# Last image of the pursuit: reading Gram cells out of the projected rows on the Vector engine instead of gathering them, with the step counts adjusted

A Trainium2 kernel in raw Bass, reviewed for correctness before it was run.

## The reference

~~~python
import numpy as np
import jax
import jax.numpy as jnp
def _softmax(x, axis=-1):
    return jax.nn.softmax(x, axis=axis)
def _gelu(x):
    return jax.nn.gelu(x, approximate=True)
def _silu(x):
    return jax.nn.silu(x)
def _sigmoid(x):
    return jax.nn.sigmoid(x)
def _layernorm(x, axis=-1, eps=1e-5):
    m = jnp.mean(x, axis=axis, keepdims=True)
    v = jnp.var(x, axis=axis, keepdims=True)
    return (x - m) / jnp.sqrt(v + eps)
def _scatter_add(tgt, idx, src, axis=0):
    return tgt.at[idx].add(src)
def _segment_sum(src, seg, n):
    return jax.ops.segment_sum(src, seg, n)
kernel_name = 'mk_conv_preact_d2_conv_nchw64_a2129e'
def setup_inputs(seed: int = 0):
    np.random.seed(seed)
    _w = jnp.asarray
    def _rec_inputs():
        import jax
        import jax.numpy as jnp
        _gk = jax.random.key(seed)
        x = -0.0003929 + 0.9999 * jax.random.normal(jax.random.fold_in(_gk, 1), (16, 64, 128, 128), jnp.float32)
        return x
    x = _rec_inputs()
    def _L0_conv_setup():
        import jax, jax.numpy as jnp
        import numpy as np
        B, CIN, COUT, H, W, K = (16, 64, 64, 128, 128, 3)
        def _circular_pad(weight, n_h, n_w):
            cout, cin, kh, kw = weight.shape
            ph, pw = (kh // 2, kw // 2)
            w = jnp.flip(weight, axis=(-2, -1))
            w = jnp.pad(w, ((0, 0), (0, 0), (0, n_h - kh), (0, n_w - kw)))
            return jnp.roll(w, shift=(-ph, -pw), axis=(-2, -1))
        key = jax.random.key(seed)
        k1, k2 = jax.random.split(key)
        x = jax.random.normal(k1, (B, CIN, H, W), dtype=jnp.float32)
        weight = jax.random.normal(k2, (COUT, CIN, K, K), dtype=jnp.float32)
        weight = weight * np.float32(np.sqrt(2.0 / (CIN * K * K)))
        return {'x': x, 'weight': weight}
    _L0_conv_all = _L0_conv_setup()
    _L0_conv_in = {k: v for k, v in _L0_conv_all.items() if k in ('weight', )}
    del _L0_conv_all
    def _L1_conv_setup():
        import jax, jax.numpy as jnp
        import numpy as np
        K_MAX = 5
        PATCH = 4
        DIAG_EPS = 1e-05
        EPS = 1e-10
        def batch_omp(X, D):
            M, B = X.shape
            N = D.shape[1]
            G = D.T @ D + DIAG_EPS * jnp.eye(N, dtype=X.dtype)
            h_bar = (D.T @ X).T
            h = h_bar
            x_stack = None
            L = jnp.ones((B, 1, 1), X.dtype)
            I = jnp.zeros((B, 0), jnp.int32)
            mask = jnp.zeros((B, N), bool)
            bidx = jnp.arange(B)
            for k in range(1, K_MAX + 1):
                scores = jnp.abs(h * (~mask).astype(h.dtype))
                index = jnp.argmax(scores, axis=1).astype(jnp.int32)
                mask = mask.at[bidx, index].set(True)
                if k > 1:
                    G_stack = G[I, index[:, None]]
                    w = jax.scipy.linalg.solve_triangular(L, G_stack[..., None], lower=True)[..., 0]
                    w_corner = jnp.sqrt(jnp.clip(1.0 - jnp.sum(w * w, axis=1, keepdims=True), DIAG_EPS))
                    top = jnp.concatenate([L, jnp.zeros((B, k - 1, 1), X.dtype)], axis=2)
                    bot = jnp.concatenate([w, w_corner], axis=1)[:, None, :]
                    L = jnp.concatenate([top, bot], axis=1)
                I = jnp.concatenate([I, index[:, None]], axis=1)
                h_stack = jnp.take_along_axis(h_bar, I, axis=1)[..., None]
                y = jax.scipy.linalg.solve_triangular(L, h_stack, lower=True)
                x_stack = jax.scipy.linalg.solve_triangular(jnp.swapaxes(L, -1, -2), y, lower=False)[..., 0]
                beta = jnp.einsum('bk,bkn->bn', x_stack, G[I])
                h = h_bar - beta
            coeffs = jnp.zeros((B, N), X.dtype).at[bidx[:, None], I].set(x_stack)
            return coeffs.T
        key = jax.random.key(seed)
        k1, k2 = jax.random.split(key)
        z = jax.random.normal(k1, (32, 64, 128, 128), dtype=jnp.float32)
        dictionary = jax.random.normal(k2, (1024, 512), dtype=jnp.float32)
        return {'z': z, 'dictionary': dictionary}
    _L1_conv_all = _L1_conv_setup()
    _L1_conv_in = {k: v for k, v in _L1_conv_all.items() if k in ('dictionary', )}
    del _L1_conv_all
    return {
        "x": x,
        "L0_conv_weight": _L0_conv_in["weight"],
        "L1_conv_dictionary": _L1_conv_in["dictionary"],
    }
def reference(x, L0_conv_weight, L1_conv_dictionary):
    import jax
    import jax.numpy as jnp
    def _L0_conv_ref(x, weight):
        import jax, jax.numpy as jnp
        import numpy as np
        B, CIN, COUT, H, W, K = (16, 64, 64, 128, 128, 3)
        def _circular_pad(weight, n_h, n_w):
            cout, cin, kh, kw = weight.shape
            ph, pw = (kh // 2, kw // 2)
            w = jnp.flip(weight, axis=(-2, -1))
            w = jnp.pad(w, ((0, 0), (0, 0), (0, n_h - kh), (0, n_w - kw)))
            return jnp.roll(w, shift=(-ph, -pw), axis=(-2, -1))
        _, _, n_h, n_w = x.shape
        w_pad = _circular_pad(weight, n_h, n_w)
        x_f = jnp.fft.fft2(x)
        w_f = jnp.fft.fft2(w_pad)
        y_f = jnp.einsum('bihw,oihw->bohw', x_f, w_f)
        y = jnp.real(jnp.fft.ifft2(y_f))
        return y.astype(x.dtype)
    def _L1_conv_ref(z, dictionary):
        import jax, jax.numpy as jnp
        import numpy as np
        K_MAX = 5
        PATCH = 4
        DIAG_EPS = 1e-05
        EPS = 1e-10
        def batch_omp(X, D):
            M, B = X.shape
            N = D.shape[1]
            G = D.T @ D + DIAG_EPS * jnp.eye(N, dtype=X.dtype)
            h_bar = (D.T @ X).T
            h = h_bar
            x_stack = None
            L = jnp.ones((B, 1, 1), X.dtype)
            I = jnp.zeros((B, 0), jnp.int32)
            mask = jnp.zeros((B, N), bool)
            bidx = jnp.arange(B)
            for k in range(1, K_MAX + 1):
                scores = jnp.abs(h * (~mask).astype(h.dtype))
                index = jnp.argmax(scores, axis=1).astype(jnp.int32)
                mask = mask.at[bidx, index].set(True)
                if k > 1:
                    G_stack = G[I, index[:, None]]
                    w = jax.scipy.linalg.solve_triangular(L, G_stack[..., None], lower=True)[..., 0]
                    w_corner = jnp.sqrt(jnp.clip(1.0 - jnp.sum(w * w, axis=1, keepdims=True), DIAG_EPS))
                    top = jnp.concatenate([L, jnp.zeros((B, k - 1, 1), X.dtype)], axis=2)
                    bot = jnp.concatenate([w, w_corner], axis=1)[:, None, :]
                    L = jnp.concatenate([top, bot], axis=1)
                I = jnp.concatenate([I, index[:, None]], axis=1)
                h_stack = jnp.take_along_axis(h_bar, I, axis=1)[..., None]
                y = jax.scipy.linalg.solve_triangular(L, h_stack, lower=True)
                x_stack = jax.scipy.linalg.solve_triangular(jnp.swapaxes(L, -1, -2), y, lower=False)[..., 0]
                beta = jnp.einsum('bk,bkn->bn', x_stack, G[I])
                h = h_bar - beta
            coeffs = jnp.zeros((B, N), X.dtype).at[bidx[:, None], I].set(x_stack)
            return coeffs.T
        D = dictionary / (jnp.linalg.norm(dictionary, axis=0, keepdims=True) + EPS)
        B, C, H, W = z.shape
        p = PATCH
        hb, wb = (H // p, W // p)
        patches = z.reshape(B, C, hb, p, wb, p).transpose(0, 2, 4, 1, 3, 5).reshape(B * hb * wb, C * p * p)
        X = patches.T
        coeffs = batch_omp(X, D)
        X_hat = D @ coeffs
        recon = X_hat.T.reshape(B, hb, wb, C, p, p).transpose(0, 3, 1, 4, 2, 5).reshape(B, C, H, W)
        return recon
    def _gn(v, G=32, eps=1e-5):
        B_, C_, H_, W_ = v.shape
        g = v.reshape(B_, G, C_ // G, H_, W_)
        m = jnp.mean(g, axis=(2, 3, 4), keepdims=True)
        s = jnp.var(g, axis=(2, 3, 4), keepdims=True)
        return ((g - m) / jnp.sqrt(s + eps)).reshape(v.shape)
    def _ln_c(v, eps=1e-6):
        m = jnp.mean(v, axis=1, keepdims=True)
        s = jnp.var(v, axis=1, keepdims=True)
        return (v - m) / jnp.sqrt(s + eps)
    def _ln_t(v, eps=1e-5):
        m = jnp.mean(v, axis=-1, keepdims=True)
        s = jnp.var(v, axis=-1, keepdims=True)
        return (v - m) / jnp.sqrt(s + eps)
    def _to_tokens(v):
        B_, C_, H_, W_ = v.shape
        return v.reshape(B_, C_, H_ * W_).transpose(0, 2, 1)
    def _from_tokens(t, like):
        B_, C_, H_, W_ = like.shape
        return t.transpose(0, 2, 1).reshape(B_, C_, H_, W_)
    x = x + _L0_conv_ref(_gn(x), L0_conv_weight)
    x = x + _L1_conv_ref(_gn(x), L1_conv_dictionary)
    return x
_drawn_inputs = setup_inputs
def setup_inputs(seed=0):
    import zlib
    import numpy as np
    out = dict(_drawn_inputs(seed))
    spreads = {}
    factors = {}
    for name, (base, spread) in spreads.items():
        noise = np.random.default_rng([zlib.crc32(name.encode()), seed]).standard_normal(out[name].shape)
        drawn = base * np.exp(spread * noise) if base else spread * noise
        out[name] = jnp.asarray(drawn.astype(out[name].dtype))
    for name, factor in factors.items():
        out[name] = (out[name] * factor).astype(out[name].dtype)
    return out
~~~

## The kernel before

This version passed the check below.

Parts that the change does not touch are left out, as marked.

~~~python
import numpy as np
import concourse.bass as bass
from concourse import mybir
from contextlib import ExitStack
F32 = mybir.dt.float32
F16 = mybir.dt.float16
BF16 = mybir.dt.bfloat16
U32 = mybir.dt.uint32
ALU = mybir.AluOpType
ACT = mybir.ActivationFunctionType
AX = mybir.AxisListType
P = 128
CIN = 64
W = 128
PAIRS = 64
TAPS = 3
PATCH = 4
DIM = CIN * PATCH * PATCH
ND = DIM // P
ATOMS = 512
NA = ATOMS // P
KMAX = 5
T = 4
GROUPS = 2
TILES = T * GROUPS
TP = PAIRS // TILES
CP = 4
ROUNDS = PAIRS // (2 * CP)
RING = 2
RROWS = 2 * CP + 2
HROWS = PAIRS + 2
COLS = W + 2
SWEEP = 8
CHUNKS = PAIRS // SWEEP
HALF = PAIRS // SWEEP // 2
SUMS = (2 * CHUNKS + 4, 2 * HALF + 4)
PARTS = 5 + HALF
QUARTERS = 4
HEAD_IMAGES = 2
TAIL_IMAGES = 2
CO_RING = 4
QP = PAIRS // QUARTERS
CE_RING = 4
XS_RING = 2
RB_RING = 2
CT_RING = 2
HOT_RING = 4
PHASES = 2
HR = PAIRS // GROUPS // PHASES
HW = ATOMS + 8
GN_EPS = 1e-5
NORM_EPS = 1e-10
DIAG_EPS = 1e-5
MARK = 1e16
GN_STEPS = 5
GN_SUMS = (2, 1)
GN_ROOT = 3
STEPS = KMAX * T
ROWS = T * sum(range(KMAX - 1))
CELLS = T * sum(range(KMAX - 1))
FORWARD = [max(0, 2 * (k - 1)) for k in range(KMAX)]
FACTOR = [1, 5] + [6] * (KMAX - 2)
ALG_OF = [FORWARD[k] + FACTOR[k] for k in range(KMAX)]
ALG = sum(ALG_OF[:KMAX - 1])
SOLVE = ALG_OF[KMAX - 1] + 1 + 2 * (KMAX - 1)
CHUNK_PLAN = {
    0: [0, 1], 1: [2], 3: [3, 4], 4: [5, 6], 5: [7],
}
HEAD = ((2, 0, 0), (2, 0, 1), (2, 0, 2), (2, 1, 0), (2, 0, 3), (2, 1, 1), (2, 0, 4), (2, 1, 2))
UNITS = ((1, 0, 0), (2, 1, 3), (1, 0, 1), (2, 1, 4), (1, 0, 2), (1, 1, 0), (1, 0, 3), (1, 1, 1), (1, 0, 4), (1, 1, 2))
TAIL = ((3, 0, 0), (4, 1, 3), (3, 0, 1), (4, 1, 4), (3, 0, 2), (3, 1, 0), (3, 0, 3), (3, 1, 1), (3, 0, 4), (3, 1, 2),
# ... lines 72 to 74 left out
HEAD_VECTOR_PLAN = {
# ... lines 76 to 78 left out
VECTOR_PLAN = {
# ... lines 80 to 82 left out
TAIL_VECTOR_PLAN = {
# ... lines 84 to 92 left out
HEAD_SCALAR_PLAN = {
# ... lines 94 to 109 left out
SCALAR_PLAN = {
# ... lines 111 to 126 left out
TAIL_SCALAR_PLAN = {
# ... lines 128 to 171 left out
HEAD_ADD_PLAN = {
}
ADD_PLAN = {
    5: [(2, (0, 0))], 6: [(2, (0, 1))], 8: [(2, (1, 0))], 9: [(2, (1, 1))],
}
TAIL_ADD_PLAN = {
# ... lines 178 to 181 left out
ROW_OF = ((0, 1, 2, 3), (4, 5, 2, 3))
KEPT = 6
HEAD_BANKS = (
# ... lines 185 to 188 left out
BANKS = (
# ... lines 190 to 193 left out
TAIL_BANKS = (
# ... lines 195 to 212 left out
def bank_of(img, images, what):
    if img < images and any((HEAD_IMAGES - img, what) in bank for bank in HEAD_BANKS):
        return [(HEAD_IMAGES - img, what) in bank for bank in HEAD_BANKS].index(True)
    if any((images - img, what) in bank for bank in TAIL_BANKS):
        return [(images - img, what) in bank for bank in TAIL_BANKS].index(True)
    return [what in bank for bank in BANKS].index(True)
def at(image, per_image, n):
    return image * per_image + n
def preact_conv_pursuit(nc, x, paired, w_taps, atoms, ident_in, avg_in, out):
    images = x.shape[0]
    gram = nc.dram_tensor("gram_rows", (ATOMS, ATOMS), F32).ap()
    marked = nc.dram_tensor("marked_rows", (ATOMS, ATOMS), F32).ap()
    cells = gram.rearrange("a (b c) -> (a b) c", c=1)
    ctx = ExitStack()
    with ctx:
        def sb(name, shape, dt=F32):
            return ctx.enter_context(nc.sbuf_tensor(name, shape, dt))
        def sem(name):
            return ctx.enter_context(nc.semaphore(name))
# ... lines 232 to 245 left out
        ce = sb("ce", [P, CE_RING, ATOMS])
        hot = sb("hot", [P, HOT_RING, ATOMS], F16)
        ct = sb("ct", [P, CT_RING, NA, T * P])
        count = sb("count", [P, ATOMS], F16)
        ident = sb("ident", [P, P])
        avg = sb("avg", [P, P + 3])
# ... lines 252 to 254 left out
        idx8 = sb("idx8", [P, T, 8], U32)
        which = sb("which", [P, CO_RING, GROUPS, KMAX, T])
        chosen = sb("chosen", [P, GROUPS, T], U32)
        cell = sb("cell", [P, GROUPS, 2, KMAX - 1, T], U32)
# ... lines 259 to 263 left out
        na = sb("na", [P, GROUPS, KMAX, T])
        sq = sb("sq", [P, KMAX, T])
        ss = sb("ss", [P, T])
        dd = sb("dd", [P, T])
        xc = sb("xc", [P, CO_RING, GROUPS, KMAX, T])
        sq_last = sb("sq_last", [P, KMAX - 1, T])
        ss_last = sb("ss_last", [P, T])
        dd_last = sb("dd_last", [P, T])
        tmp = sb("tmp", [P, KMAX, T])
        tmp_last = sb("tmp_last", [P, KMAX, T])
        mv = sb("mv", [P, 2, 5])
# ... lines 275 to 281 left out
        conv_ps = ctx.enter_context(nc.psum_tensor("conv_ps", [P, 2, CP, W], F32))
        gen_ps = [ctx.enter_context(nc.psum_tensor(f"gen_ps{n}", [P, ATOMS], F32)) for n in range(3)]
        ct_ps = ctx.enter_context(nc.psum_tensor("ct_ps", [P, NA, P], F32))
        score = [ctx.enter_context(nc.psum_tensor(f"score{n}", [P, ATOMS], F32)) for n in range(2)]
# ... lines 286 to 303 left out
        h_updated = [sem(f"h_updated{g}") for g in range(GROUPS)]
        score_ready = [sem(f"score_ready{g}") for g in range(GROUPS)]
        top_found = [sem(f"top_found{g}") for g in range(GROUPS)]
        aimed = [sem(f"aimed{g}") for g in range(GROUPS)]
        located = [sem(f"located{g}") for g in range(GROUPS)]
        which_ready = [sem(f"which_ready{g}") for g in range(GROUPS)]
        atom_found = [sem(f"atom_found{g}") for g in range(GROUPS)]
        cell_found = [sem(f"cell_found{g}") for g in range(GROUPS)]
        signed = [sem(f"signed{g}") for g in range(GROUPS)]
        v_loaded = [sem(f"v_loaded{g}") for g in range(GROUPS)]
        v_last = [sem(f"v_last{g}") for g in range(GROUPS)]
        alg_step = [sem(f"alg_step{g}") for g in range(GROUPS)]
        row_step = [sem(f"row_step{g}") for g in range(GROUPS)]
        row_loaded = [[sem(f"row_loaded{g}_{t}") for t in range(T)] for g in range(GROUPS)]
        solve_step = sem("solve_step")
        hot_step = sem("hot_step")
        ce_step = sem("ce_step")
        ce_turned = sem("ce_turned")
        ct_ready = sem("ct_ready")
        recon_done = sem("recon_done")
        recon_out = sem("recon_out")
        atoms_in = sem("atoms_in")
        squared = sem("squared")
        summed = sem("summed")
        rooted = sem("rooted")
        inverse = sem("inverse")
        scaled = sem("scaled")
        gram_done = sem("gram_done")
        gram_copied = sem("gram_copied")
        gram_out = sem("gram_out")
        turned = sem("turned")
        turned_copied = sem("turned_copied")
        LATER = STEPS - T
        ones = h[:, 7, 0:P]
        norm = [h[:, n, 0:ATOMS] for n in range(7)]
        def quarter(q):
            return slice(q * QP, (q + 1) * QP)
        def place(g, ph):
            return quarter(g * PHASES + ph)
        def chunk_in(eng, c, image):
            eng.dma_start(xs[:, c % XS_RING], x[image][:, c * SWEEP:(c + 1) * SWEEP, :]).then_inc(xs_loaded[c % XS_RING], 16)
# ... lines 345 to 347 left out
        def swept(c):
            g, n = divmod(c, ROUNDS // GROUPS)
            return xa[:].rearrange("p (g a h) w -> p g a h w", g=GROUPS, a=PHASES)[:, g, :, CP * n:CP * (n + 1)]
        def statistics(act, i, part):
            n, part = divmod(part, PARTS)
            def step(m, out_, in_, func, accum, **args):
                if m or i > 0:
                    act.wait_ge(x_sums[n], at(i, SUMS[n], m))
                act.activation(out_, in_, func, accum_out=accum, **args).then_inc(x_sums[n], 1)
            def total(c, square):
                if n:
# ... lines 359 to 361 left out
                elif i == 0:
                    if not square and c * SWEEP % QP == 0:
                        act.wait_ge(x_loaded[c * SWEEP // QP], 16)
                    rows = xa[:, c * SWEEP:(c + 1) * SWEEP, :]
                    to = rows
                else:
                    if not square:
                        act.wait_ge(xs_loaded[c % XS_RING],
# ... lines 370 to 374 left out
                elif c == 0:
                    m = 2 * square
                else:
                    m = 2 * c + 1 + square
                if square:
                    step(m, to, rows, ACT.Square, sums[n][:, 1, c:c + 1], bias=minus_shift[n][:, 0:1])
                else:
                    step(m, to, rows, ACT.Identity, sums[n][:, 0, c:c + 1])
            one_of = 1.0 / (PAIRS * W)
            if n == 0 and part < PARTS - 1:
                total(part, 0)
                if part == 0:
# ... lines 387 to 393 left out
                if part == 1:
                    act.wait_ge(x1_ready, at(i, ROUNDS, HALF))
                    step(0, few[n][:, 0:HALF], sums[n][:, 0, 0:HALF], ACT.Identity, minus_shift[n][:, 0:1],
                         scale=-2 * one_of)
            elif part < PARTS - 1:
                total(part - 4 + HALF, 1)
            else:
                step(SUMS[n] - 3, few[n][:], sums[n][:, 0, :], ACT.Identity, mv[:, n, 0:1], scale=one_of)
                step(SUMS[n] - 2, few[n][:], sums[n][:, 1, :], ACT.Identity, shifted[n][:, 0:1], scale=one_of)
                step(SUMS[n] - 1, few[n][:, 0:1], mv[:, n, 0:1], ACT.Square, shifted[n][:, 1:2],
                     bias=minus_shift[n][:, 0:1])
                act.wait_ge(x_sums[n], at(i, SUMS[n], SUMS[n]))
                act.activation(mv[:, n, 1:2], shifted[n][:, 1:2], ACT.Identity, scale=-1.0,
                               bias=shifted[n][:, 0:1]).then_inc(gn_ready[n], 1)
                act.activation(mv[:, n, 2:5], avg[:, P:], ACT.Copy, scale=mv[:, n, 0:1]).then_inc(gn_ready[n], 1)
        def kept(img, g, k, t):
            if img == images - 1 and g == 1 and k == 2:
                return xs[:, t // 2, t % 2 * CP:(t % 2 + 1) * CP, :].rearrange("p r w -> p (r w)")
            if img == images - 1 and g == 1 and k == 3:
                return xh[:].rearrange("p n r w -> p (n r w)")[:, t * ATOMS:(t + 1) * ATOMS]
            return u[:, t, ROW_OF[g][k], :]
        def first_image(sp):
            for q in range(QUARTERS):
                sp.dma_start(xa[:, quarter(q), :], x[0][:, quarter(q), :]).then_inc(x_loaded[q], 16)
        def first_rows(sp):
            for r in range(RING):
                rows_in(sp, r, 0)
        def first_statistics(act):
            for part in range(PARTS):
                statistics(act, 0, part)
        setup(nc, ctx, sem, w_taps, atoms, ident_in, avg_in, dn, taps, tap_sum, ones, count, ident, avg, eps, plus_minus, rd,
              atoms_in, first_image, first_rows, first_statistics)
        block = ctx.enter_context(nc.Block())
# ... lines 427 to 442 left out
                        if i + 1 < images:
                            sp.wait_ge(x_sums[0], at(i + (c >= XS_RING), SUMS[0], 2 * ((c - XS_RING) % CHUNKS) + 3))
                            chunk_in(sp, c, i + 1)
            for i in range(images):
                period(i)
            for n in range(GROUPS * PHASES):
                sp.wait_ge(x1_out[n], 16 * images)
            for n in range(RB_RING):
                sp.wait_ge(recon_added[n], 16 * GROUPS * PHASES * images // RB_RING)
        @block.gpsimd
        def _(pool):
            def gather(img, g, k):
                if k > 0:
                    pool.wait_ge(cell_found[g], at(img, KMAX - 1, k))
                    for t in range(T):
                        for j in range(k):
                            pool.indirect_dma_start(
                                v[:, g, k - 1, j, t:t + 1], None, cells,
                                bass.IndirectOffsetOnAxis(ap=cell[:, g, k // (KMAX - 1), j, t:t + 1], axis=0))\
                                .then_inc(v_loaded[g] if k < KMAX - 1 else v_last[g], 16)
                if k < KMAX - 1:
                    pool.wait_ge(atom_found[g], at(img, KMAX - 1, k + 1))
                    if img == images - 1 and g == 1 and k == 2:
                        pool.wait_ge(x_sums[0], at(img, SUMS[0], SUMS[0]))
                    elif img == images - 1 and g == 1 and k == 3:
                        pool.wait_ge(conv_done, at(img, ROUNDS, ROUNDS))
                    for t in range(T):
                        pool.indirect_dma_start(kept(img, g, k, t), None, marked,
                                                bass.IndirectOffsetOnAxis(ap=chosen[:, g, t:t + 1], axis=0))\
                            .then_inc(row_loaded[g][t], 16)
            def add(img, g, ph):
# ... lines 474 to 492 left out
        def _(act):
            def extra(what, img):
                kind, *a = what
                if kind == "ct":
                    g, t = a
                    n = g * T + t
                    act.wait_ge(ce_turned, at(img, TILES, n + 1))
                    if not (img == 0 and g < CT_RING):
                        act.wait_ge(recon_done, at(img, GROUPS * ND, (g + 1 - CT_RING) * ND))
                    act.activation(ct[:, g % CT_RING, :, t * P:(t + 1) * P], ct_ps[:], ACT.Copy).then_inc(ct_ready, 1)
                elif kind == "re":
# ... lines 504 to 506 left out
                    m = g * PHASES + ph
                    if pj == 0 and not (img == 0 and m < RB_RING):
                        act.wait_ge(recon_added[m % RB_RING], at(img, 16 * GROUPS * PHASES // RB_RING, 16 * (m // RB_RING)))
                    act.activation(rb[:, (g * PHASES + ph) % RB_RING].rearrange("p h (w j) -> p j h w", j=PATCH)[:, pj],
                                   gen_ps[bank_of(img, images, ("re", g, d))][:].rearrange("p (h w) -> p h w", h=HR), ACT.Copy).then_inc(recon_out, 1)
                elif kind == "z":
                    t, = a
                    q = img % 2
                    act.wait_ge(gn_step[1], at(img, GN_STEPS, GN_STEPS))
                    if not (img == 0 and t < 2):
                        act.wait_ge(corr_done, at(img, TILES, t - 1))
                    for ph in range(2):
# ... lines 519 to 530 left out
                elif kind == "ev":
                    c, = a
                    act.wait_ge(conv_done, at(img, ROUNDS, c + 1))
                    if c == 0:
                        act.wait_ge(shift_ready, at(img, 1, 1))
                    if img > 0 and c % (ROUNDS // GROUPS) == 0:
                        for ph in range(PHASES):
                            act.wait_ge(x1_out[c // (ROUNDS // GROUPS) * PHASES + ph], at(img, 16, 0))
                    if img > 0:
                        act.wait_ge(z_ready, at(img - 1, TILES, c + 1))
                    act.activation(swept(c), conv_ps[:], ACT.Identity, bias=shift[:, 0:1],
                                   accum_out=sums[1][:, 0, c:c + 1]).then_inc(x1_ready, 1)
                    if img == 0 and c == 0:
                        act.wait_ge(atoms_in, 16)
                        for d in range(ND):
                            act.activation(u[:, d // 2, d % 2, :], dn[:, d, :], ACT.Square).then_inc(squared, 1)
                    elif img == 0 and c == 2:
                        act.wait_ge(summed, 1)
                        act.activation(norm[0], gen_ps[2][:], ACT.Sqrt).then_inc(rooted, 1)
# ... lines 550 to 557 left out
            def root(image, n):
                gs = gsc[n]
                act.wait_ge(gn_sum[n], at(image, GN_SUMS[n], 1))
                act.activation(gs[:, 6:9], st_ps[:, 5 * n + 2:5 * n + 5], ACT.Square, accum_out=gs[:, 0:1]).then_inc(gn_root[n], 1)
                act.wait_ge(gn_root[n], at(image, GN_ROOT, 1))
                act.activation(gs[:, 1:2], st_ps[:, 5 * n + 1:5 * n + 2], ACT.Identity, bias=gs[:, 0:1]).then_inc(gn_root[n], 1)
                act.wait_ge(gn_root[n], at(image, GN_ROOT, 2))
                act.activation(gs[:, 2:3], gs[:, 1:2], ACT.Sqrt, bias=eps[:, 0:1]).then_inc(gn_root[n], 1)
            def period(i, order, plan):
                for b, what in plan.get(-1, ()):
                    extra(what, i - b)
                for n, (back, g, k) in enumerate(order):
                    img = i - back
                    scored.append((img, g, k))
                    for t in range(T):
                        if k > 0:
                            act.wait_ge(h_updated[g], at(img, LATER, (k - 1) * T + t + 1))
                        else:
                            act.wait_ge(h_ready, at(img, TILES, g * T + t + 1))
                        if t > 1:
                            act.wait_ge(top_found[g], at(img, STEPS, k * T + t - 1))
                        elif k == 0 and len(scored) > 1:
                            image, other, step = scored[-2]
                            act.wait_ge(top_found[other], at(image, STEPS, step * T + t + 3))
# ... lines 582 to 591 left out
        def _(dve):
            def extra(what, img):
# ... lines 594 to 598 left out
                elif kind == "ce":
                    g, pair = a
                    first = g * T + 2 * pair
                    for j in range(KMAX):
                        if j > 0:
                            for n in (first, first + 1):
                                t = n % T
                                m = first * (KMAX - 1) + 2 * (j - 1) + t % 2
                                if not (img == 0 and m < HOT_RING):
                                    two, step = divmod(m - HOT_RING, 2 * (KMAX - 1))
                                    dve.wait_ge(ce_step, at(img, TILES * KMAX, 2 * KMAX * two + step + 3))
                                dve.tensor_scalar(hot[:, m % HOT_RING, :], count[:], which[:, img % CO_RING, g, j, t:t + 1], None,
                                                  ALU.is_equal).then_inc(hot_step, 1)
                        for n in (first, first + 1):
                            t, place = n % T, n % CE_RING
                            coef = xc[:, img % CO_RING, g, j, t:t + 1]
                            if j == 0:
                                if t == 0:
                                    dve.wait_ge(solve_step, at(img, GROUPS * SOLVE, (g + 1) * SOLVE))
                                if not (img == 0 and n < CE_RING):
                                    dve.wait_ge(ce_turned, at(img, TILES, n - CE_RING + 1))
                                dve.tensor_scalar(ce[:, place, :], count[:], which[:, img % CO_RING, g, 0, t:t + 1], coef,
                                                  ALU.is_equal, ALU.mult).then_inc(ce_step, 1)
                            else:
                                m = first * (KMAX - 1) + 2 * (j - 1) + t % 2
                                dve.wait_ge(hot_step, at(img, TILES * (KMAX - 1), m + 1))
                                dve.wait_ge(ce_step, at(img, TILES * KMAX, first * KMAX + 2 * (j - 1) + t % 2 + 1))
                                dve.scalar_tensor_tensor(ce[:, place, :], hot[:, m % HOT_RING, :], coef, ce[:, place, :],
                                                         ALU.mult, ALU.add).then_inc(ce_step, 1)
            def gn_part(i, par, n, part):
                gs = gsc[n]
                def after(step):
                    dve.wait_ge(gn_step[n], at(i, GN_STEPS, step))
                if part == 1:
                    dve.wait_ge(gn_root[n], at(i, GN_ROOT, GN_ROOT))
                    dve.reciprocal(gs[:, 3:4], gs[:, 2:3]).then_inc(gn_step[n], 1)
                    after(1)
                    dve.tensor_scalar(gs[:, 4:5], gs[:, 1:2], GN_EPS, gs[:, 3:4], ALU.add, ALU.mult).then_inc(gn_step[n], 1)
                    after(2)
                    dve.tensor_scalar(gs[:, 5:6], gs[:, 4:5], gs[:, 2:3], 0.5, ALU.add, ALU.mult)\
                        .then_inc(gn_step[n], 1)
                    after(3)
                    dve.reciprocal(fac[par][:, n, 0:1], gs[:, 5:6]).then_inc(gn_step[n], 1)
                    after(4)
                    dve.tensor_scalar(fac[par][:, n, 1:2], st_ps[:, 5 * n:5 * n + 1], -1.0, fac[par][:, n, 0:1],
                                      ALU.mult, ALU.mult).then_inc(gn_step[n], 1)
                    if i == 0 and n == 1:
                        gram_rows(NA - 1)
                    if n == 0:
                        if i > 0:
                            dve.wait_ge(conv_done, at(i, ROUNDS, 0))
                        scale = fac[par][:, 0, 0:1]
                        dve.tensor_scalar(wc[:, :, CIN:], taps[:, :, 0:P], scale, None, ALU.mult).then_inc(weights_ready, 1)
                        dve.tensor_scalar(wc[:, :, 0:CIN], taps[:, :, CIN:P], scale, None, ALU.mult).then_inc(weights_ready, 1)
                        dve.tensor_scalar(wq[:], taps[:, :, P:], scale, None, ALU.mult).then_inc(weights_ready, 1)
                        dve.wait_ge(weights_ready, at(i, 5, 2))
                        even = wc[0:CIN, 1].rearrange("p (b c) -> p b c", c=CIN)[:, 0:3:2]
# ... lines 656 to 658 left out
                        dve.tensor_tensor(odd, odd, ident[CIN:P, CIN:P], ALU.add).then_inc(weights_ready, 1)
                else:
                    if i > 0:
                        dve.wait_ge(x1_ready, at(i, ROUNDS, 0))
                    dve.wait_ge(gn_sum[n], at(i, GN_SUMS[n], 2))
                    dve.tensor_copy(shift[:], st_ps[:, 10:11]).then_inc(shift_ready, 1)
            def gram_rows(a):
# ... lines 666 to 668 left out
                diag = u[:, a, 0, a * P:(a + 1) * P]
                dve.scalar_tensor_tensor(diag, ident[:], DIAG_EPS, diag, ALU.mult, ALU.add).then_inc(gram_copied, 1)
                dve.wait_ge(gram_copied, 4 * a + 2)
                dve.tensor_copy(u[:, a, 1, :], u[:, a, 0, :]).then_inc(gram_copied, 1)
                dve.wait_ge(gram_copied, 4 * a + 3)
                diag = u[:, a, 1, a * P:(a + 1) * P]
                dve.scalar_tensor_tensor(diag, ident[:], MARK, diag, ALU.mult, ALU.add).then_inc(gram_copied, 1)
            def normalise_atoms():
                dve.wait_ge(rooted, 1)
# ... lines 678 to 680 left out
                dve.wait_ge(inverse, 2)
                dve.tensor_tensor(norm[3], gen_ps[2][:], norm[2], ALU.mult).then_inc(inverse, 1)
                dve.wait_ge(inverse, 3)
                dve.tensor_tensor(norm[4], norm[3], norm[1], ALU.add).then_inc(inverse, 1)
                dve.wait_ge(inverse, 4)
                dve.tensor_scalar(norm[5], norm[4], 0.5, NORM_EPS, ALU.mult, ALU.add).then_inc(inverse, 1)
                dve.wait_ge(inverse, 5)
                dve.reciprocal(norm[6], norm[5]).then_inc(inverse, 1)
                dve.wait_ge(inverse, 6)
                for d in range(ND):
                    dve.tensor_tensor(dn[:, d, :], dn[:, d, :], norm[6], ALU.mult).then_inc(scaled, 1)
            searched = []
            def search(img, g, k, between):
# ... lines 694 to 702 left out
                dve.tensor_tensor(h[:, g * T:(g + 1) * T, ATOMS:HW], top8[:, :, k:k + 1].to_broadcast([P, T, 8]),
                                  plus_minus[:].unsqueeze(1).to_broadcast([P, T, 8]), ALU.mult).then_inc(aimed[g], 1)
                between(2.5)
                for t in range(T):
                    dve.wait_ge(aimed[g], at(img, KMAX, k + 1))
                    dve.max_index(idx8[:, t, :], h[:, g * T + t, ATOMS:HW], h[:, g * T + t, :]).then_inc(located[g], 1)
                between(3)
                dve.wait_ge(located[g], at(img, STEPS, (k + 1) * T))
                dve.tensor_tensor(which[:, img % CO_RING, g, k, :], idx8[:, :, 0], idx8[:, :, 1], ALU.min).then_inc(which_ready[g], 1)
                if k < KMAX - 1:
                    dve.tensor_tensor(chosen[:, g, :], idx8[:, :, 0], idx8[:, :, 1], ALU.min).then_inc(atom_found[g], 1)
                dve.tensor_tensor(pos[:], idx8[:, :, 0], idx8[:, :, 1], ALU.is_lt).then_inc(signed[g], 1)
                if k > 0:
                    dve.wait_ge(which_ready[g], at(img, KMAX, k + 1))
                    dve.scalar_tensor_tensor(cell[:, g, k // (KMAX - 1), 0:k, :], which[:, img % CO_RING, g, 0:k, :], float(ATOMS),
                                             which[:, img % CO_RING, g, k:k + 1, :].to_broadcast([P, k, T]), ALU.mult, ALU.add)\
                        .then_inc(cell_found[g], 1)
                dve.wait_ge(signed[g], at(img, 2 * KMAX, 2 * k + 1))
                dve.scalar_tensor_tensor(hsel[:, img % 2, g, :], pos[:], 0.5, top8[:, :, k], ALU.subtract, ALU.mult)\
                    .then_inc(signed[g], 1)
                between(3.5)
            def factor_row(img, g, k, wait, step, n, tmp_, squares, total, pivot):
                for j in range(k - 1):
                    if j:
                        wait(n)
                    dve.tensor_tensor(tmp_[:, j + 1:k, :], nl[:, g, j:k - 1, j, :],
                                      v[:, g, k - 1, j:j + 1, :].to_broadcast([P, k - 1 - j, T]), ALU.mult).then_inc(step, 1)
                    wait(n + 1)
                    dve.tensor_tensor(v[:, g, k - 1, j + 1:k, :], v[:, g, k - 1, j + 1:k, :], tmp_[:, j + 1:k, :], ALU.add)\
                        .then_inc(step, 1)
                    n += 2
                wait(n)
                dve.scalar_tensor_tensor(nl[:, g, k - 1, 0:k, :], v[:, g, k - 1, 0:k, :], -1.0, rd[:, g, 0:k, :],
                                         ALU.mult, ALU.mult).then_inc(step, 1)
                wait(n + 1)
                dst = squares[:, 0:k, :] if k > 1 else total[:].rearrange("p (a t) -> p a t", a=1)
                dve.tensor_tensor(dst, nl[:, g, k - 1, 0:k, :], v[:, g, k - 1, 0:k, :], ALU.mult).then_inc(step, 1)
                n += 2
                wait(n)
                if k > 1:
                    dve.tensor_reduce(total[:], squares[:, 0:k, :].rearrange("p j t -> p t j"), axis=AX.X, op=ALU.add)\
                        .then_inc(step, 1)
                    n += 1
                    wait(n)
                dve.tensor_scalar(pivot[:], total[:], 1.0, DIAG_EPS, ALU.add, ALU.max).then_inc(step, 1)
                wait(n + 1)
                dve.reciprocal(rd[:, g, k, :], pivot[:]).then_inc(step, 1)
                wait(n + 2)
                dve.scalar_tensor_tensor(na[:, g, k, :], hsel[:, img % 2, g, :], -2.0, rd[:, g, k, :], ALU.mult, ALU.mult)\
                    .then_inc(step, 1)
            def algebra(img, g, k):
                dve.wait_ge(signed[g], at(img, 2 * KMAX, 2 * k + 2))
                if k == 0:
                    dve.tensor_scalar(na[:, g, 0, :], hsel[:, img % 2, g, :], -2.0, None, ALU.mult).then_inc(alg_step[g], 1)
                    return
                def wait(n):
                    dve.wait_ge(alg_step[g], at(img, ALG, n))
                dve.wait_ge(v_loaded[g], at(img, 16 * CELLS, 16 * T * sum(range(k + 1))))
                factor_row(img, g, k, wait, alg_step[g], sum(ALG_OF[:k]), tmp, sq, ss, dd)
            def coefficients(img, g):
                n = g * SOLVE
                def wait(n):
                    dve.wait_ge(solve_step, at(img, GROUPS * SOLVE, n))
                dve.wait_ge(alg_step[g], at(img, ALG, ALG))
                dve.wait_ge(signed[g], at(img, 2 * KMAX, 2 * KMAX))
                dve.wait_ge(v_last[g], at(img, 16 * T * (KMAX - 1), 16 * T * (KMAX - 1)))
                factor_row(img, g, KMAX - 1, wait, solve_step, n, tmp_last, sq_last, ss_last, dd_last)
                n += ALG_OF[KMAX - 1]
                wait(n)
                dve.tensor_scalar(xc[:, img % CO_RING, g], na[:, g], -1.0, None, ALU.mult).then_inc(solve_step, 1)
                n += 1
                for k in range(KMAX - 1, 0, -1):
                    wait(n)
                    dve.tensor_tensor(tmp[:, 0:k, :], nl[:, g, k - 1, 0:k, :],
                                      xc[:, img % CO_RING, g, k:k + 1, :].to_broadcast([P, k, T]), ALU.mult).then_inc(solve_step, 1)
                    wait(n + 1)
                    dve.tensor_tensor(xc[:, img % CO_RING, g, 0:k, :], xc[:, img % CO_RING, g, 0:k, :], tmp[:, 0:k, :], ALU.add)\
                        .then_inc(solve_step, 1)
                    n += 2
            def project(img, g, k, between):
                rows = T * sum(range(k))
                dve.wait_ge(alg_step[g], at(img, ALG, sum(ALG_OF[:k + 1])))
                for pair in range(0, T, 2):
                    row = rows + pair * k
                    for j in range(k):
                        for t in (pair, pair + 1):
                            if j == 0:
                                dve.wait_ge(row_loaded[g][t], at(img, 16 * (KMAX - 1), 16 * (k + 1)))
                            else:
                                dve.wait_ge(row_step[g], at(img, ROWS, row + (j - 1) * 2 + t - pair + 1))
                            dve.scalar_tensor_tensor(kept(img, g, k, t), kept(img, g, j, t), nl[:, g, k - 1, j, t:t + 1],
                                                     kept(img, g, k, t), ALU.mult, ALU.add).then_inc(row_step[g], 1)
                    for t in (pair, pair + 1):
                        if k == 0:
                            dve.wait_ge(row_loaded[g][t], at(img, 16 * (KMAX - 1), 16))
                        else:
                            dve.wait_ge(row_step[g], at(img, ROWS, row + (k - 1) * 2 + t - pair + 1))
                        hh = h[:, g * T + t, 0:ATOMS]
                        dve.scalar_tensor_tensor(hh, kept(img, g, k, t), na[:, g, k, t:t + 1], hh, ALU.mult, ALU.add)\
                            .then_inc(h_updated[g], 1)
                    between(1 + pair / 4)
            def period(i, order, plan):
                for b, what in plan.get(-1, ()):
                    extra(what, i - b)
                for n, (back, g, k) in enumerate(order):
# ... lines 808 to 811 left out
                    if k > 0:
                        algebra(i - back, g, k - 1)
                        between(0.5)
                        project(i - back, g, k - 1, between)
                    else:
                        for s in (0.5, 1, 1.5):
                            between(s)
# ... lines 819 to 829 left out
        def _(pe):
            def turn(img, g, t):
                n = g * T + t
                pe.wait_ge(ce_step, at(img, TILES * KMAX, 2 * KMAX * (n // 2) + 2 * KMAX - 1 + n % 2))
                if img == 0 and n == 0:
                    pe.wait_ge(turned_copied, 2 * NA)
                else:
                    pe.wait_ge(ct_ready, at(img, TILES, n))
                for a in range(NA):
                    last = pe.transpose(ct_ps[:, a, :], ce[:, n % CE_RING, a * P:(a + 1) * P], ident[:])
                last.then_inc(ce_turned, 1)
            def room(m, taken, count):
                if m in free:
                    pe.wait_ge(*free[m])
                free[m] = (taken, count)
            def recon(img, g, d):
                pe.wait_ge(ct_ready, at(img, TILES, (g + 1) * T))
# ... lines 847 to 852 left out
            def correlate(img, t):
                if img == 0 and t == 0:
                    gram_block(NA - 1)
                    pe.wait_ge(gram_copied, 4 * NA - 3)
# ... lines 857 to 885 left out
            def average(i, n):
                if n == 0 and i > 0:
                    pe.wait_ge(gn_step[1], at(i - 1, GN_STEPS, GN_STEPS))
                if i == 0 and n == 1:
                    gram_block(2)
                pe.wait_ge(gn_ready[n], at(i, 2, 2))
# ... lines 892 to 896 left out
            def convolve(i, c):
# ... lines 898 to 900 left out
                pe.wait_ge(rows_loaded[c % RING], at(i, 16 * ROUNDS // RING, 16 * (c // RING + 1)))
                if not (i == 0 and c == 0):
                    pe.wait_ge(x1_ready, at(i, ROUNDS, c))
                rows = xh[:, c % RING]
# ... lines 905 to 908 left out
                for tap in range(TAPS):
                    for a in range(PHASES):
                        first, second = slice(0, CIN), slice(CIN, P)
                        above, below = (first, second) if a == 0 else (second, first)
                        pe.matmul(conv_ps[above, a], wq[second, tap, :], rows[second, a:a + 2 * CP - 1:2, tap:tap + W],
                                  start=False, stop=(tap == TAPS - 1))
                        last = pe.matmul(conv_ps[below, a], wq[first, tap, :], rows[first, a + 2:a + 2 * CP + 1:2, tap:tap + W],
                                         start=False, stop=(tap == TAPS - 1))
                last.then_inc(conv_done, 1)
                if i == 0 and c == 1:
                    norms()
                elif i == 0 and c in (4, 5):
                    gram_block(c - 4)
                elif i == 1:
# ... lines 923 to 1145 left out
            tail(images)
def setup(nc, ctx, sem, w_taps, atoms, ident_in, avg_in, dn, taps, tap_sum, ones, count, ident, avg, eps, plus_minus, rd,
          atoms_in, first_image, first_rows, first_statistics):
    consts_in = sem("consts_in")
# ... lines 1150 to 1152 left out
    with nc.Block() as block:
# ... lines 1154 to 1166 left out
        def _(pool):
            pool.iota(count[:], [[1, ATOMS]], base=0, channel_multiplier=0,
                      allow_small_or_imprecise_dtypes=True).then_inc(counted, 1)
            pool.wait_ge(counted, 1)
# ... lines 1171 to 1187 left out
def kernel(x, L0_conv_weight, L1_conv_dictionary):
# ... lines 1189 to 1195 left out
    channel, parity = np.tile([1, -1], CIN), np.repeat([1, -1], CIN)
# ... lines 1197 to 1208 left out
    ins = [nc.dram_tensor(n, a.shape, mybir.dt.from_np(a.dtype), kind="ExternalInput").ap() for n, a in arrays.items()]
    y = nc.dram_tensor("y_rows", (images, GROUPS, PHASES, P, HR, W), F32, kind="ExternalOutput").ap()
# ... lines 1211 to 1213 left out
    got = np.stack([got[:, :, 0], got[:, :, 1, ::-1]], axis=2)
    return np.ascontiguousarray(got.transpose(0, 4, 1, 5, 2, 3, 6)).reshape(x.shape)
~~~

## The change

In the last image no later image's pursuit work hides the latency of the per-cell indirect gathers. From the third chosen atom on, only the cell against the first atom is therefore still fetched from DRAM. The others are picked out of the rows already held in SBUF, with a one-hot compare, a multiply and a summed accumulator output. Those rows have already been orthogonalised by `project`, so the picked values are already forward-substituted, and `factor_row` skips its forward steps. Helper functions recompute the semaphore totals for the shorter sequence.

~~~diff
--- before.py
+++ after.py
@@ -315,8 +315,9 @@
         alg_step = [sem(f"alg_step{g}") for g in range(GROUPS)]
         row_step = [sem(f"row_step{g}") for g in range(GROUPS)]
         row_loaded = [[sem(f"row_loaded{g}_{t}") for t in range(T)] for g in range(GROUPS)]
         solve_step = sem("solve_step")
+        cell_read = [sem(f"cell_read{g}") for g in range(GROUPS)]
         hot_step = sem("hot_step")
         ce_step = sem("ce_step")
         ce_turned = sem("ce_turned")
         ct_ready = sem("ct_ready")
@@ -405,8 +406,20 @@
                 act.wait_ge(x_sums[n], at(i, SUMS[n], SUMS[n]))
                 act.activation(mv[:, n, 1:2], shifted[n][:, 1:2], ACT.Identity, scale=-1.0,
                                bias=shifted[n][:, 0:1]).then_inc(gn_ready[n], 1)
                 act.activation(mv[:, n, 2:5], avg[:, P:], ACT.Copy, scale=mv[:, n, 0:1]).then_inc(gn_ready[n], 1)
+        def read_in_place(img, g, k):
+            return img == images - 1 and k > 1
+        def cells_by(img, g, k):
+            return sum(T if read_in_place(img, g, n) else T * n for n in range(1, k + 1))
+        def steps_of(img, g, k):
+            return FACTOR[k] if read_in_place(img, g, k) else ALG_OF[k]
+        def steps_by(img, g, k):
+            return sum(steps_of(img, g, n) for n in range(k + 1))
+        def solved(img, g):
+            return at(img, GROUPS * SOLVE, (g + 1) * solve_steps(img, g))
+        def solve_steps(img, g):
+            return SOLVE - ALG_OF[KMAX - 1] + steps_of(img, g, KMAX - 1)
         def kept(img, g, k, t):
             if img == images - 1 and g == 1 and k == 2:
                 return xs[:, t // 2, t % 2 * CP:(t % 2 + 1) * CP, :].rearrange("p r w -> p (r w)")
             if img == images - 1 and g == 1 and k == 3:
@@ -454,9 +467,9 @@
             def gather(img, g, k):
                 if k > 0:
                     pool.wait_ge(cell_found[g], at(img, KMAX - 1, k))
                     for t in range(T):
-                        for j in range(k):
+                        for j in range(1 if read_in_place(img, g, k) else k):
                             pool.indirect_dma_start(
                                 v[:, g, k - 1, j, t:t + 1], None, cells,
                                 bass.IndirectOffsetOnAxis(ap=cell[:, g, k // (KMAX - 1), j, t:t + 1], axis=0))\
                                 .then_inc(v_loaded[g] if k < KMAX - 1 else v_last[g], 16)
@@ -613,9 +626,9 @@
                             t, place = n % T, n % CE_RING
                             coef = xc[:, img % CO_RING, g, j, t:t + 1]
                             if j == 0:
                                 if t == 0:
-                                    dve.wait_ge(solve_step, at(img, GROUPS * SOLVE, (g + 1) * SOLVE))
+                                    dve.wait_ge(solve_step, solved(img, g))
                                 if not (img == 0 and n < CE_RING):
                                     dve.wait_ge(ce_turned, at(img, TILES, n - CE_RING + 1))
                                 dve.tensor_scalar(ce[:, place, :], count[:], which[:, img % CO_RING, g, 0, t:t + 1], coef,
                                                   ALU.is_equal, ALU.mult).then_inc(ce_step, 1)
@@ -720,10 +733,22 @@
                 dve.wait_ge(signed[g], at(img, 2 * KMAX, 2 * k + 1))
                 dve.scalar_tensor_tensor(hsel[:, img % 2, g, :], pos[:], 0.5, top8[:, :, k], ALU.subtract, ALU.mult)\
                     .then_inc(signed[g], 1)
                 between(3.5)
+            def read_cells(img, g, k):
+                dve.wait_ge(which_ready[g], at(img, KMAX, k + 1))
+                dve.wait_ge(row_step[g], at(img, ROWS, T * sum(range(k))))
+                for j in range(1, k):
+                    for t in range(T):
+                        m = T * sum(range(1, k - 1)) + (j - 1) * T + t
+                        if m:
+                            dve.wait_ge(cell_read[g], m)
+                        dve.scalar_tensor_tensor(hot[:, g, :], count[:], which[:, img % CO_RING, g, k, t:t + 1],
+                                                 kept(img, g, j, t), ALU.is_equal, ALU.mult,
+                                                 accum_out=v[:, g, k - 1, j, t:t + 1]).then_inc(cell_read[g], 1)
+                dve.wait_ge(cell_read[g], T * sum(range(1, k)))
             def factor_row(img, g, k, wait, step, n, tmp_, squares, total, pivot):
-                for j in range(k - 1):
+                for j in range(0 if read_in_place(img, g, k) else k - 1):
                     if j:
                         wait(n)
                     dve.tensor_tensor(tmp_[:, j + 1:k, :], nl[:, g, j:k - 1, j, :],
                                       v[:, g, k - 1, j:j + 1, :].to_broadcast([P, k - 1 - j, T]), ALU.mult).then_inc(step, 1)
@@ -756,19 +781,25 @@
                     dve.tensor_scalar(na[:, g, 0, :], hsel[:, img % 2, g, :], -2.0, None, ALU.mult).then_inc(alg_step[g], 1)
                     return
                 def wait(n):
                     dve.wait_ge(alg_step[g], at(img, ALG, n))
-                dve.wait_ge(v_loaded[g], at(img, 16 * CELLS, 16 * T * sum(range(k + 1))))
-                factor_row(img, g, k, wait, alg_step[g], sum(ALG_OF[:k]), tmp, sq, ss, dd)
+                if read_in_place(img, g, k):
+                    read_cells(img, g, k)
+                dve.wait_ge(v_loaded[g], at(img, 16 * CELLS, 16 * cells_by(img, g, k)))
+                factor_row(img, g, k, wait, alg_step[g], steps_by(img, g, k - 1), tmp, sq, ss, dd)
             def coefficients(img, g):
-                n = g * SOLVE
+                n = g * solve_steps(img, g)
                 def wait(n):
                     dve.wait_ge(solve_step, at(img, GROUPS * SOLVE, n))
-                dve.wait_ge(alg_step[g], at(img, ALG, ALG))
+                dve.wait_ge(alg_step[g], at(img, ALG, steps_by(img, g, KMAX - 2)))
                 dve.wait_ge(signed[g], at(img, 2 * KMAX, 2 * KMAX))
-                dve.wait_ge(v_last[g], at(img, 16 * T * (KMAX - 1), 16 * T * (KMAX - 1)))
+                if read_in_place(img, g, KMAX - 1):
+                    read_cells(img, g, KMAX - 1)
+                    dve.wait_ge(v_last[g], at(img, 16 * T * (KMAX - 1), 16 * T))
+                else:
+                    dve.wait_ge(v_last[g], at(img, 16 * T * (KMAX - 1), 16 * T * (KMAX - 1)))
                 factor_row(img, g, KMAX - 1, wait, solve_step, n, tmp_last, sq_last, ss_last, dd_last)
-                n += ALG_OF[KMAX - 1]
+                n += steps_of(img, g, KMAX - 1)
                 wait(n)
                 dve.tensor_scalar(xc[:, img % CO_RING, g], na[:, g], -1.0, None, ALU.mult).then_inc(solve_step, 1)
                 n += 1
                 for k in range(KMAX - 1, 0, -1):
@@ -780,9 +811,9 @@
                         .then_inc(solve_step, 1)
                     n += 2
             def project(img, g, k, between):
                 rows = T * sum(range(k))
-                dve.wait_ge(alg_step[g], at(img, ALG, sum(ALG_OF[:k + 1])))
+                dve.wait_ge(alg_step[g], at(img, ALG, steps_by(img, g, k)))
                 for pair in range(0, T, 2):
                     row = rows + pair * k
                     for j in range(k):
                         for t in (pair, pair + 1):
~~~

## The check

The check is the build for the chip, then a run in the instruction-level simulator with its race detector on. The run must end, and the outputs must be finite and agree with the reference within bounds. The ways it can end:

A. it passes
B. a data race: two accesses to the same memory (SBUF, PSUM or DRAM) that nothing orders, a PSUM bank conflict among them
C. a semaphore race: a wait that different increments can meet, or an increment or clear that is not ordered with a wait and can change what the wait sees
D. deadlock or hang: instructions wait on each other for ever, whether the build finds the cycle, the simulator stops, or the run times out
E. NaN or inf turns up in an output or on the way
F. wrong values: finite, but they differ from the reference by more than the check allows
G. a read of memory that was never written or still holds another tile's data, or an access out of bounds
H. the build refuses the kernel: no space, an operand or instruction that the hardware rules do not allow, or a check of the builder such as low-precision accumulation
I. the chip stops the program with an error

## The review, before the run

**Algebra.** `project` builds row m as marked row m plus the sum over j<m of `nl[m-1, j]` times kept row j. The forward loop applies the same recurrence to `v`, with the same factors and the same ascending j. Kept row m at column idx_k is therefore the finished `v[m]`. Gram and marked rows differ only on the diagonal, and a new atom is not one already chosen. Cell j=0 needs no substitution and still comes from `cells`.

**One-hot read.** `count` is F16 holding 0..511, which is exact, and the existing `ce` code already compares it with `which`. Marked columns give 0 · 1e16 = 0. The sum has one nonzero term and lands in F32 `v`. The F16 `hot` output is scratch. Every `kept` form is [P, 512], the xs and xh views included.

**Gather counts (last image).**
- `v_loaded` receives T, T, T DMAs for k=1,2,3, and `cells_by` gives 4, 8, 12.
- `v_last` receives T, and the wait is `16 * T`.
- Only the last image is shortened, so every `at(img, …)` base still holds.

**Algebra counts.** `ALG_OF` is [1, 5, 8, 10, 12]. In place, `factor_row` issues 6 steps for k>1, which equals `FACTOR`. The totals by k=0..3 are 1, 6, 12, 18. `project`, `algebra` and `coefficients` all use `steps_by`.

**Solve counts.** The total per group becomes 21 − 12 + 6 = 15. Group 1 starts at 15, and `solved` waits for 15 and 30. The visible `ce` wait was updated. A wait on `SOLVE` or `ALG` in the omitted lines would be stale, but none is indicated.

**`cell_read`.** It counts 4, 8 and 12 increments for k=2,3,4, so it stands at 4, 12, 24. The final wait `T * sum(range(1, k))` gives the same numbers. Inside the loop m starts at 0, 4 and 12, so each instruction waits for all earlier ones. The semaphore is per group and used in one image only.

**Kept rows ready.** `row_step` must reach T·sum(range(k)), which is 4, 12, 24 for k=2,3,4. That is exactly the increments through `project(k-1)`, which precedes this point in DVE order, so no cycle arises.

**Kept rows still alive.** The new reads extend the life of group 0's rows 1–3 to `coefficients`. `ROW_OF` shares slots 2 and 3 with group 1, but in the last image `kept` sends group 1 to xs and xh. The preceding image's (2,1,4) comes before (1,0,2) in `TAIL`, so its use of those slots is over.

**`hot` as scratch: least trust.** `read_cells` writes `hot[:, g, :]`, slots 0 and 1 of the `ce` ring, and waits on no `ce_step`.
- In a `ce` extra, `first*(KMAX-1)` is a multiple of 8. Hence j=1 and j=3 use slots 0,1, and j=2 and j=4 use slots 2,3.
- Before its two j=4 updates, `ce` waits for `first * KMAX + 2 * (j - 1) + t % 2 + 1`, the completion of both j=3 updates. Those are the last readers of slots 0,1.
- Only readers of slots 2,3 can be outstanding when the extra ends. An extra runs whole, so `read_cells` never splits one.
- In the other direction, `read_cells` ends by waiting for its last write before a later `ce` can rewrite the slot.

**`v` writes.** The accumulator writes j≥1 and the DMA writes j=0, so the cells are disjoint. DVE had already waited for the previous image's DMAs and finished its reads. `factor_row` reads after both waits, and `coefficients` waits for `v_last` as well.

**Resources.** Two more semaphores and no new memory. The remaining unknown is how the builder treats `accum_out` on `scalar_tensor_tensor` with an F16 main output. The accumulator itself is F32.

Chances: A 84, B 5, C 2, D 2, E 1, F 3, G 1, H 2, I 0.

Forecast: A

## The result

The version passed the check. It also gave the right result on a Trainium2 chip.

## Which parts matter

Each of these was run through the same check:

- the change without its part at lines 617 to 617 (from `dve.wait_ge(solve_step, at(img, GROUPS * SOLVE, (g + 1) * SOLVE))`) of the kernel before: deadlocked ("DeadlockException: Deadlock detected! / simulate(): machine quiescent with 5 timeline(s) still parked — deadlock: /   core 0 I-11948: parked on SemWait { wait: SyncWait { sync_type: semaphore, id: 170, ant_name: Some("ce_turned"), wait_mode: sem_ge_imm, wait_value: Some(121), wait_reg: None }, receive_overhead_ns: 4 }")
- the change without its part at lines 760 to 784 (from `dve.wait_ge(v_loaded[g], at(img, 16 * CELLS, 16 * T * sum(range(k + 1)`) of the kernel before: deadlocked ("DeadlockException: Deadlock detected! / simulate(): machine quiescent with 15 timeline(s) still parked — deadlock: /   core 0 I-11835: parked on SemWait { wait: SyncWait { sync_type: semaphore, id: 131, ant_name: Some("h_updated0"), wait_mode: sem_ge_imm, wait_value: Some(249), wait_reg: None }, receive_overhead_ns: 8 }")

## Why

**The counts decide, and two runs agree with them.** `ALG_OF` is [1, 5, 8, 10, 12], so `ALG` is 24 and `SOLVE` is 12 + 1 + 8 = 21. In the last image `factor_row` skips its forward loop for k > 1 and issues 6 steps. `alg_step` then ends at 1, 6, 12, 18 for k = 0 to 3, which is what `steps_by` returns. `solve_step` grows by 15 per group, and `solved` waits for 15 and 30 past the image's base.

**Run without line 617.** In the last of 16 images the base is 15 · 42 = 630. Group 0 of `coefficients` raises `solve_step` to 645, and the old wait of `ce` asks for 651. The printed wait, `ce_turned` at 121, is 15 · 8 + 1: the first transposed tile of that image. Its transpose waits for `ce_step`, which `ce` raises on DVE behind the unmet wait. Group 1 could lift the count only to 660, and its own old wait would ask for 672. The message lists one of five parked timelines, so that DVE stood at 651 is inferred.

**Run without lines 760 to 784.** These hold the changes to `algebra`, `coefficients` and `project`. `h_updated0` at 249 is 15 · 16 + 9, that is k = 3, t = 0, raised by `project(15, 0, 2)`. In DVE order `algebra(15, 0, 2)` stands before that `project`. Its old wait on `v_loaded` asks for 16 · 12 = 192 past the base, while the shortened gathers of k = 1 and 2 give 16 · 8 = 128. The k = 3 gather would bring 192, but Pool holds it behind `cell_found`, which DVE raises in the later search. Had that wait been met, `project` would still ask `alg_step` for 14 where 12 arrive.

**Only the last image is short.** `at(image, per_image, n)` fixes each image's base. `return img == images - 1 and k > 1` leaves no later image to inherit a lower total. The same shortcut in an earlier image would put the later bases of the shortened semaphores out of reach (not run).

**The rows are final when read.** `dve.wait_ge(row_step[g], at(img, ROWS, T * sum(range(k))))` asks for 4, 12, 24 at k = 2, 3, 4. `project` adds 4, 8, 12 for k = 1, 2, 3, all earlier on DVE. Kept rows have had the recurrence applied that the forward loop would apply to `v`, so skipping that loop in place is right. Keeping it would apply the substitution twice (not run). Group 0's slots 2 and 3 survive because `kept` sends group 1's rows 2 and 3 of that image to `xs` and `xh`.

**`v` is complete.** The DMA writes j = 0 and the accumulator writes j ≥ 1. `factor_row` follows both the closing `cell_read` wait (4, 12, 24) and the `v_loaded` or `v_last` wait.

**`hot` as scratch.** `read_cells` writes slots 0 and 1. In `ce` their last readers are the j = 3 updates, and the j = 4 updates wait for `ce_step` counts 7 and 8 of the pair, which are those two. Taking slots 2 and 3 instead could have met j = 4 readers that no visible wait in `read_cells` covers (not run).

**Numerics.** `MARK` is finite, so an unmatched column contributes 0, and one term survives each sum.

**Not settled.** No run removes the `which_ready`, `row_step` or `cell_read` waits of `read_cells` alone (the run without lines 760 to 784 drops the calls to it, but deadlocks at a wait that has nothing to do with them), so their need rests on the code. The pass does not show whether the accumulator sums before or after the F16 rounding of the main output, only that the error stays in bounds.

## On a chip

A simulator pass does not by itself show that one Vector instruction sees what the one before it wrote: the Trainium skill's page "VectorE: DVE Perf Modes" reports stale reads on trn2 between consecutive Vector instructions with no semaphore. Here the code puts the `cell_read` wait between the accumulator writes and `factor_row`, and the version gave the right result on a Trainium2 chip, though one right result does not prove every ordering.

## The review in hindsight

The review was right, and the step that decided it was redoing the totals with numbers. It had `alg_step` at 1, 6, 12, 18, `solve_step` at 15 and 30, and `v_loaded` at 4, 8, 12 gathers, each set against the wait that reads it. The two runs with a part left out deadlock, by the reckoning above, at such waits: 651 asked where 645 arrive, and 192 asked where 128 arrive.

Its second useful step was to name `hot` as the place of least trust and close it with the `ce_step` wait of the j = 4 updates, since `read_cells` itself waits on no `ce_step`. The pass with the race detector on agrees. It also noticed that the `at(img, …)` bases hold because the last image alone is shortened.

Its open point, `accum_out` on `scalar_tensor_tensor` with an F16 main output, was fairly left as an unknown, and the build accepted it. No real flaw shows. It did not work out what a stale wait would do in numbers, but a forecast of a pass did not need that.

## What to carry to other kernels

When a change makes one trip issue fewer increments, list every wait on each affected semaphore and recompute it for that trip; in each of the two runs with a part left out, the first stale total reached is enough to explain the deadlock. Then check whether any later trip builds its base on the full per-trip total, since shortening is simplest in the last trip. Where a ring buffer is borrowed as scratch, find the last accesses to exactly those slots, the wait that proves them done, and the wait that finishes the scratch write before the ring uses the slots again.
